# A change to a kernel

A Trainium2 kernel in raw Bass. Each change is traced through the code before it is run; then its result is given, and at the end why.

## The inputs

From the reference program:

~~~python
kernel_name = 'mk_xattn_ffn_d1_seqx_r8_0d9b15'
~~~

The reference program's inputs, by name, type and shape:

~~~text
x: float32 [32, 128, 128]
ctx_1024: float32 [32, 128, 128]
L0_xattn_Wq: float32 [128, 128]
L0_xattn_bq: float32 [128]
L0_xattn_Wk: float32 [128, 128]
L0_xattn_bk: float32 [128]
L0_xattn_Wv: float32 [128, 128]
L0_xattn_bv: float32 [128]
L0_xattn_Wo: float32 [128, 128]
L0_xattn_bo: float32 [128]
L0_ffn_Wr: float32 [128, 8]
L0_ffn_br: float32 [8]
L0_ffn_W1: float32 [8, 128, 512]
L0_ffn_b1: float32 [8, 512]
L0_ffn_W2: float32 [8, 512, 256]
L0_ffn_b2: float32 [8, 256]
L0_ffn_W3: float32 [8, 256, 128]
L0_ffn_b3: float32 [8, 128]
~~~

## The kernel

This version passes the check below. Parts that the changes do not touch are left out, as marked.

~~~python
import concourse.bass as bass
from concourse import mybir
from contextlib import ExitStack
F32 = mybir.dt.float32
F32R = mybir.dt.float32r
BF16 = mybir.dt.bfloat16
I32 = mybir.dt.int32
ALU = mybir.AluOpType
ACT = mybir.ActivationFunctionType
AX = mybir.AxisListType
P = 128
D = 128
NB = 32
NH = 16
DH = 8
NG = 4
NJ = 4
PAIRS = NB // 2
T = 2 * P
NE = 8
D1, D2 = 4 * D, 2 * D
EPS = 1e-5
SCALE = DH ** -0.5
TOKENS = NB * P
REGION = TOKENS + P
ROW = 2 * D + 1
NT = NB + NE - 1
WB = NE * REGION
NU = 3
NG6 = 2 * NU
WA = D1 + 2 * D + 6
C_ID, C_LT, C_ONE, C_MASK, C_FIRST, C_REGION, C_TRI, C_JT = 0, P, 2 * P, 3 * P, 3 * P + 4, 3 * P + 12, 3 * P + 20, 3 * P + 84
C_HALF = C_JT + NT
C_TOK = C_HALF + 2
C_ALL = C_TOK + NB
def build(nc, x, ctxT, wqT, wkT, wvT, woT, bqk, bv, bo, wr, br, wa, w2, b3, cst, tok, out):
    scratch = nc.dram_tensor("scratch", (WB + P, ROW), F32, kind="Internal").ap()
    ctx = ExitStack()
    with ctx:
        def sb(name, shape, dt=F32, where=ctx):
            return where.enter_context(nc.sbuf_tensor(name, shape, dt))
        def sem(name):
            return ctx.enter_context(nc.semaphore(name))
        C = sb("C", [P, C_ALL])
        Tok = sb("Tok", [P, NB], I32)
        LtOne = sb("LtOne", [P, 2, P], BF16)
        WqkT = sb("WqkT", [P, 2, D])
# ... lines 48 to 57 left out
        X = sb("X", [P, NB, D])
# ... lines 59 to 79 left out
        padrow = sb("padrow", [P, NE], I32)
        PadTile = sb("PadTile", [P, ROW])
        with ExitStack() as att:
            ctxs = sb("ctxs", [P, 2, T], where=att)
            xnT = sb("xnT", [P, T], where=att)
            HL = sb("HL", [P, 4, T], where=att)
            HLm = sb("HLm", [P, 3, NJ, T], where=att)
            Qst = sb("Qst", [P, 2, NG, T], where=att)
            Kbd = sb("Kbd", [P, 2, NG, NJ, T], where=att)
            Kst = sb("Kst", [P, 2, NG, T], where=att)
            Qbd = sb("Qbd", [P, 2, NG, NJ, T], where=att)
            Vst = sb("Vst", [P, 2, 2, 8, DH, 4], where=att)
            shiftT = sb("shiftT", [2 * NH, P], where=att)
            Ex = sb("Ex", [P, NG, NJ * P], where=att)
            OTs = sb("OTs", [P, 4 * P], where=att)
            On = sb("On", [P, D], where=att)
            OT = sb("OT", [P, P], where=att)
            x2T = sb("x2T", [P, T], where=att)
        with ExitStack() as ffn:
            cnt = sb("cnt", [P, NE], where=ffn)
# ... lines 100 to 109 left out
            G = sb("G", [P, 2 * NU, ROW], where=ffn)
            GT = sb("GT", [P, NU, P], where=ffn)
# ... lines 112 to 115 left out
            XB = sb("XB", [P, NU, D], where=ffn)
            OUT = sb("OUT", [P, NU, D], where=ffn)
        ps = [ctx.enter_context(nc.psum_tensor(f"bank{k}", [P, 512], F32)) for k in range(8)]
        psT, psS, psO, psD, psA, psM = ps[0:2], ps[2:4], ps[4], ps[5], ps[6], ps[7]
        ps1, ps2, psY, psX = ps[0:4], ps[4:6], ps[6], ps[7]
        S = {}
        for name in """x_in ctx_in0 ctx_in1 wqk_in wv_in wo_in small_in w_in tok_in
                const_zero lt_ready bd_zero
                ln_stats ln_rstd xn_ready xnT_ps xnT_sb v_ps v_sb qk_ps hi_ready lo_ready masked masked_act
                s_in kst_in qbd_in s_ps max_done shT_ps shT_sb shift_in
                st_ps exp_done pv_ps ot_sb d_ps on_ready e_ps oT_sb f_ps bias_added x2_ready x2n_ready
                ln2_stats ln2_rstd numbered x2T_ps x2T_sb lg_ps onehot_ready rk_ps pos_ready scattered
                c_ln c_shift c_norm c_ln2 c_lg0 c_lg c_pos c_tab base_ready
                tables pad_in passed
                g_ps g_sb w_ready l1_ps h1_ready l2_ps h2_ready l3_ps xb_ready y_ready""".split():
            S[name] = sem(name)
        for g in range(NG6):
            S[f"g_in{g}"] = sem(f"g_in{g}")
            S[f"stored{g}"] = sem(f"stored{g}")
        def apart(eng):
            eng.sem_inc(S["passed"], 1)
        TOTAL = {"x_in": 32}
        for names, total in (("xn_ready xnT_ps xnT_sb v_ps v_sb qk_ps lo_ready masked ln_stats ln_rstd", PAIRS),
                             ("ln2_stats ln2_rstd numbered x2n_ready x2T_ps x2T_sb lg_ps onehot_ready rk_ps pos_ready", PAIRS),
                             ("hi_ready", 2 * PAIRS), ("masked_act", 3 * PAIRS), ("bias_added c_lg0", PAIRS), ("s_in", 32 * PAIRS),
                             ("kst_in qbd_in", 48 * PAIRS), ("shift_in scattered", 16 * NB), ("s_ps st_ps exp_done max_done", 4 * NB),
                             ("c_shift pv_ps", 2 * NB), ("c_pos", 4 * PAIRS),
                             ("shT_ps shT_sb ot_sb d_ps on_ready e_ps oT_sb f_ps x2_ready", NB)):
            for name in names.split():
                TOTAL[name] = total
        def W(eng, name, value):
            if isinstance(value, int):
                value = min(value, TOTAL.get(name, value))
                if value <= 0:
                    return
            eng.wait_ge(S[name], value)
            if not isinstance(value, int) and eng in (nc.sync, nc.gpsimd):
                apart(eng)
        class Chain:
            def __init__(self, eng, name, turn, per):
                self.eng, self.name, self.base, self.per, self.k = eng, name, turn * per, per, 0
            def did(self, ins):
                self.k += 1
                assert self.k <= self.per, self.name
                ins.then_inc(S[self.name], 1)
            def again(self, alone=False):
                value = self.base + self.k
                self.eng.wait_ge(S[self.name], value)
                if alone and not isinstance(value, int):
                    apart(self.eng)
        FIRST, LAST = -3, PAIRS + 1
        def turns_of(eng, first, stop, by):
            return eng.Fori(first, stop - by + 1, by)
        def all_steps(eng, step):
            for i in range(FIRST, 3):
                step(i, i % 2)
            with turns_of(eng, 3, PAIRS - 3, 2) as i:
                step(i, 1)
                step(i + 1, 0)
            for i in range(PAIRS - 3, LAST + 1):
                step(i, i % 2)
        def on(i, shift, lo=0, hi=PAIRS):
            return not isinstance(i, int) or lo <= i + shift < hi
        def moved(eng, name, m, c):
            eng.wait_ge(S[f"{name}{c % NG6}"], 16 * (m + c // NG6 + 1))
            if not isinstance(m, int) and eng in (nc.sync, nc.gpsimd):
                apart(eng)
        def column(table, m, c):
            return table[0:1, c:c + 1] if isinstance(m, int) else table[0:1, bass.ds(NG6 * m + c, 1)]
        def all_tiles(eng, step, head, tail):
            for c in range(head):
                step(0, c)
            with eng.Fori(0, (NT - head - tail) // NG6) as m:
                for c in range(head, head + NG6):
                    step(m, c)
            for c in range(NT - tail, NT):
                step(0, c)
        block = ctx.enter_context(nc.Block())
        @block.sync
        def _(sp):
            sp.dma_start(X[:, 0:4, :], x[:, 0:4, :]).then_inc(S["x_in"], 16)
            sp.dma_start(C[:], cst).then_inc(S["small_in"], 16)
            sp.dma_start(WqkT[:, 0, :], wqT).then_inc(S["wqk_in"], 16)
            sp.dma_start(WqkT[:, 1, :], wkT).then_inc(S["wqk_in"], 16)
# ... lines 200 to 206 left out
            sp.dma_start(Tok[:], tok).then_inc(S["tok_in"], 16)
            sp.dma_start(X[:, 4:NB, :], x[:, 4:NB, :]).then_inc(S["x_in"], 16)
            def step(i, par):
                for k in range(2):
                    n = 2 * i + k
                    if not isinstance(i, int) or 0 <= n + 1 < NB:
                        b, kk = (par + k) % 2, 1 - k
                        W(sp, "shT_sb", n + 2)
                        W(sp, "st_ps", 4 * (n - 2))
                        sp.dma_start(Qbd[96:98, b, :, :, kk * P:(kk + 1) * P].rearrange("r g j t -> r (g j) t"),
                                     shiftT[:, :]).then_inc(S["shift_in"], 16)
                    if k == 0 and on(i, 3):
                        W(sp, "qk_ps", i + 2)
                        W(sp, "v_ps", i + 2)
                        sp.dma_start(ctxs[:, (par + 1) % 2, :], ctxT[:, (i + 3) * T:(i + 4) * T] if isinstance(i, int)
                                     else ctxT[:, bass.ds((i + 3) * T, T)]).then_inc(S[f"ctx_in{(par + 1) % 2}"], 16)
                    if k == 1 and on(i, 2):
                        W(sp, "masked", i + 3)
                        W(sp, "masked_act", 3 * (i + 3))
                        W(sp, "s_ps", 8 * (i + 1))
                        if isinstance(i, int) and i == -2:
                            sp.wait_ge(S["bd_zero"], 5)
                        sp.dma_start(Qst[0:32, par, :, :], HL[:, 0, :]).then_inc(S["s_in"], 16)
                        sp.dma_start(Kbd[0:32, par, :, :, :].rearrange("r g j t -> r g (j t)"),
                                     HLm[:, 2, :, :].rearrange("p j t -> p (j t)")).then_inc(S["s_in"], 16)
                        W(sp, "st_ps", 8 * (i + 1))
                        for s, part in enumerate((2, 3, 2)):
                            sp.dma_start(Kst[32 * s:32 * s + 32, par, :, :], HL[:, part, :]).then_inc(S["kst_in"], 16)
                        for s, part in enumerate((0, 0, 1)):
                            sp.dma_start(Qbd[32 * s:32 * s + 32, par, :, :, :].rearrange("r g j t -> r g (j t)"),
                                         HLm[:, part, :, :].rearrange("p j t -> p (j t)")).then_inc(S["qbd_in"], 16)
                if not isinstance(i, int):
                    return
                if i == -2:
                    sp.dma_start(WAll[:], wa).then_inc(S["w_in"], 16)
                    sp.dma_start(B3[:], b3).then_inc(S["w_in"], 16)
                if i == -1:
                    sp.dma_start(W2All[:], w2).then_inc(S["w_in"], 16)
# ... lines 245 to 248 left out
            for e in range(NE):
                r = sp.value_load(padrow[0:1, e:e + 1], min_val=0, max_val=WB - P)
                sp.dma_start(scratch[bass.ds(r, P), :], PadTile[:]).then_inc(S["pad_in"], 16)
            sp.wait_ge(S["scattered"], 16 * NB)
            sp.wait_ge(S["pad_in"], 16 * (NE + 1))
            sp.wait_ge(S["tables"], 3)
            def tile(m, c):
                if c >= NG6:
                    moved(sp, "stored", m, c - NG6)
                r = sp.value_load(column(trow_i, m, c), min_val=0, max_val=WB)
                sp.dma_start(G[:, c % NG6, :], scratch[bass.ds(r, P), :]).then_inc(S[f"g_in{c % NG6}"], 16)
# ... lines 260 to 263 left out
        def _(pe):
            mm = nc.tensor.matmul
            def a_transpose(i):
                W(pe, "xn_ready", i + 4)
                W(pe, "v_sb", i + 2)
                W(pe, "c_pos", 4 * (i - 1))
                for k in range(2):
                    ins = nc.tensor.transpose(psA[:, k * P:(k + 1) * P], xn[:, k, :], ident)
                ins.then_inc(S["xnT_ps"], 1)
            def ctx_here(p, par):
                W(pe, f"ctx_in{par}", 8 * p + 16 - 8 * par)
            def a_qk(i, par):
                ctx_here(i + 2, par)
                W(pe, "xnT_sb", i + 3)
                W(pe, "x2T_sb", i - 1)
                mm(psA[:, 0:T], WqkT[:, 0, :], xnT[:], start=True, stop=True)
                mm(psA[:, T:2 * T], WqkT[:, 1, :], ctxs[:, par, :], start=True, stop=True).then_inc(S["qk_ps"], 1)
            def a_values(i, par):
                ctx_here(i + 1, (par + 1) % 2)
                W(pe, "lo_ready", i + 3)
                W(pe, "x2T_sb", i - 1)
                W(pe, "xnT_sb", i + 3)
                for k in range(2):
                    ins = mm(psA[:, k * P:(k + 1) * P], ctxs[:, (par + 1) % 2, k * P:(k + 1) * P], WvT[:],
                             start=True, stop=True)
                return ins
            def scores(n, b, k, j):
                if j == 0 and k == 0:
                    W(pe, "s_in", 32 * (n // 2 + 1) if isinstance(n, int) else 16 * n + 32)
                W(pe, "max_done", 4 * n + j - 1)
                mm(psS[j % 2][:, :], Qst[:, b, j, k * P:(k + 1) * P].bitcast(F32R),
                   Kbd[:, b, j, :, k * P:(k + 1) * P].bitcast(F32R), start=True, stop=True).then_inc(S["s_ps"], 1)
            def scores_t(n, b, k, g):
                if g == 0:
                    if k == 0:
                        W(pe, "kst_in", 48 * (n // 2 + 1) if isinstance(n, int) else 24 * n + 48)
                        W(pe, "qbd_in", 48 * (n // 2 + 1) if isinstance(n, int) else 24 * n + 48)
                    W(pe, "shift_in", 16 * (n + 1))
                W(pe, "exp_done", 4 * n + g - 1)
                mm(psT[g % 2][:, :], Kst[:, b, g, k * P:(k + 1) * P].bitcast(F32R),
                   Qbd[:, b, g, :, k * P:(k + 1) * P].bitcast(F32R), start=True, stop=True).then_inc(S["st_ps"], 1)
            def weighted(n, b, k, rd):
                W(pe, "exp_done", 4 * n + 2 * rd + 2)
                if rd == 0:
                    W(pe, "ot_sb", n)
                for c in range(4):
                    u = 4 * rd + c
                    ins = mm(psO[32 * c:32 * c + 32, rd * T:(rd + 1) * T],
                             Vst[:, b, k, u, :, :].rearrange("p d j -> p (d j)"),
                             Ex[:, u // 2, (u % 2) * T:(u % 2 + 1) * T], start=True, stop=True,
                             tile_position=(0, 32 * c))
                ins.then_inc(S["pv_ps"], 1)
            def out_t(n):
                W(pe, "ot_sb", n + 1)
                W(pe, "oT_sb", n)
                for rd in range(2):
                    for j in range(2):
                        ins = nc.tensor.transpose(psD[:, j * T + rd * P:j * T + (rd + 1) * P],
                                                  OTs[:, rd * T + j * P:rd * T + (j + 1) * P], ident)
                ins.then_inc(S["d_ps"], 1)
            def step(i, par):
                for k in range(2):
                    n = 2 * i + k
                    b1 = (par + 1) % 2
                    exists = lambda s: not isinstance(i, int) or 0 <= n + s < NB
                    if exists(0):
                        scores_t(n, par, k, 0)
                        scores_t(n, par, k, 1)
                    if exists(-2):
                        W(pe, "oT_sb", n - 1)
                        W(pe, "shT_sb", n + 1)
                        mm(psM[:, 256:384], OT[:], WoT[:], start=True, stop=True).then_inc(S["f_ps"], 1)
                    if exists(2):
                        scores(n + 2, b1, k, 0)
                        scores(n + 2, b1, k, 1)
                    if k == 0 and on(i, -2):
                        W(pe, "x2T_sb", i - 1)
                        W(pe, "x2_ready", n - 1)
                        for kk in range(2):
                            ins = mm(psM[:, 384 + kk * NE:384 + (kk + 1) * NE], x2T[:, kk * P:(kk + 1) * P], Wr[:],
                                     start=True, stop=True)
                        ins.then_inc(S["lg_ps"], 1)
                    if k == 0 and on(i, 2):
                        a_qk(i, par)
                    if exists(1):
                        W(pe, "c_shift", 2 * (n + 2))
                        W(pe, "x2_ready", n - 1)
                        if k == 0:
                            W(pe, "c_lg0", i - 1)
                        nc.tensor.transpose(psM[0:2 * NH, 0:P], shift[:], ident).then_inc(S["shT_ps"], 1)
                    if exists(-1):
                        out_t(n - 1)
                    if exists(0):
                        weighted(n, par, k, 0)
                        scores_t(n, par, k, 2)
                        scores_t(n, par, k, 3)
                    if exists(2):
                        scores(n + 2, b1, k, 2)
                        scores(n + 2, b1, k, 3)
                    if k == 0 and on(i, 1):
                        a_values(i, par).then_inc(S["v_ps"], 1)
                    if k == 0 and on(i, -2):
                        W(pe, "onehot_ready", i - 1)
                        if not on(i, 1):
                            W(pe, "x2T_sb", i - 1)
                        lt, one = LtOne[:, 0, :], LtOne[:, 1, :]
                        mm(psA[:, 256:264], lt, onehot[:, 0, :], start=True, stop=True)
                        mm(psA[:, 264:272], lt, onehot[:, 1, :], start=True, stop=False)
                        mm(psA[:, 264:272], one, onehot[:, 0, :], start=False, stop=True)
                        mm(psA[:, 272:280], one, onehot[:, 0, :], start=True, stop=False)
                        mm(psA[:, 272:280], one, onehot[:, 1, :], start=False, stop=True).then_inc(S["rk_ps"], 1)
                    if k == 1 and on(i, 3):
                        a_transpose(i)
# ... lines 377 to 381 left out
                    if k == 1 and on(i, -1):
# ... lines 383 to 386 left out
                        for kk in range(2):
                            ins = nc.tensor.transpose(psA[:, kk * P:(kk + 1) * P], Row[:, b1, kk, D:2 * D], ident)
                        ins.then_inc(S["x2T_ps"], 1)
            pe.wait_ge(S["small_in"], 16)
            pe.wait_ge(S["wqk_in"], 48)
            pe.wait_ge(S["wv_in"], 32)
            pe.wait_ge(S["wo_in"], 64)
            pe.wait_ge(S["lt_ready"], 1)
            pe.wait_ge(S["bd_zero"], 5)
            all_steps(pe, step)
            pe.wait_ge(S["c_pos"], 4 * PAIRS)
            def load(m, c):
                moved(pe, "g_in", m, c)
                W(pe, "g_sb", NG6 * m + c)
                nc.tensor.transpose(psX[:, 0:P], G[:, c % NG6, D:2 * D], ident).then_inc(S["g_ps"], 1)
            def layer1(m, c):
                t, u, b = NG6 * m + c, c % NU, c % 2
                pe.wait_ge(S["g_sb"], t + 1)
                pe.wait_ge(S["w_ready"], t + 1)
                if c >= 2:
                    pe.wait_ge(S["h1_ready"], 4 * (t - 1))
                for f in range(4):
                    ins = mm(ps1[2 * b + f // 2][:, (f % 2) * P:(f % 2 + 1) * P], Ws[:, u, f * P:(f + 1) * P],
                             GT[:, u, :], start=True, stop=True)
                    if f % 2:
                        ins.then_inc(S["l1_ps"], 1)
            def layer2(m, c):
                t, u = NG6 * m + c, c % NU
                for h in range(2):
                    if c >= 1:
                        pe.wait_ge(S["h2_ready"], 2 * (t - 1) + h + 1)
                    for f in range(4):
                        if h == 0:
                            pe.wait_ge(S["h1_ready"], 4 * t + f + 1)
                        ins = mm(ps2[h][:, 0:P], W2s[:, u, f * D2 + h * P:f * D2 + (h + 1) * P],
                                 H1[:, u, f, :], start=(f == 0), stop=(f == 3))
                    ins.then_inc(S["l2_ps"], 1)
            def layer3(m, c):
                t, u = NG6 * m + c, c % NU
                W(pe, "y_ready", t)
                for h in range(2):
                    pe.wait_ge(S["h2_ready"], 2 * t + h + 1)
                    ins = mm(psY[:, 0:D], H2[:, u, h, :], Ws[:, u, D1 + h * D:D1 + (h + 1) * D],
                             start=(h == 0), stop=(h == 1))
                ins.then_inc(S["l3_ps"], 1)
            def turn(m, c):
                layer1(m, c)
                if c >= 2:
                    layer3(m, c - 2)
                if c + 1 < NT:
                    load(m, c + 1)
                if c >= 1:
                    layer2(m, c - 1)
# ... lines 440 to 445 left out
        def _(act):
            A = nc.scalar.activation
            def exponentials(n, g):
                W(act, "st_ps", 4 * n + g + 1)
                W(act, "pv_ps", 2 * (n - 1) + g // 2 + 1)
                A(Ex[:, g, :], psT[g % 2][:, :], ACT.Exp, scale=SCALE).then_inc(S["exp_done"], 1)
            def masks(i, first, stop):
                W(act, "lo_ready", i + 3)
                W(act, "qbd_in", 48 * (i + 2))
                for j in range(first, stop):
                    nc.scalar.mul(HLm[:, :, j, :], HL[:, 0:3, :],
                                  C[:, C_MASK + j:C_MASK + j + 1]).then_inc(S["masked_act"], 1)
            def step(i, par):
                for k in range(2):
                    n = 2 * i + k
                    b1 = (par + 1) % 2
                    exists = lambda s: not isinstance(i, int) or 0 <= n + s < NB
                    if exists(-1):
                        W(act, "pv_ps", 2 * n)
                        W(act, "d_ps", n - 1)
                        nc.scalar.copy(OTs[:], psO[:, :]).then_inc(S["ot_sb"], 1)
                    if exists(0):
                        exponentials(n, 0)
                        exponentials(n, 1)
                    if k == 0 and on(i, 2):
                        W(act, "qk_ps", i + 3)
                        W(act, "kst_in", 48 * (i + 2))
                        W(act, "s_in", 32 * (i + 2))
                        W(act, "masked", i + 2)
                        for q in range(2):
                            A(HL[:, 2 * q, :].bitcast(F32R), psA[:, q * T:(q + 1) * T], ACT.Identity,
                              bias=Bqk[:, q:q + 1]).then_inc(S["hi_ready"], 1)
                    if exists(1):
                        W(act, "shT_ps", n + 2)
                        W(act, "shift_in", 16 * (n + 1))
                        nc.scalar.copy(shiftT[:], psM[0:2 * NH, 0:P]).then_inc(S["shT_sb"], 1)
                    if k == 1 and on(i, 2):
                        masks(i, 3, 4)
                    if exists(0):
                        exponentials(n, 2)
                        exponentials(n, 3)
                    if k == 1 and on(i, 3):
                        W(act, "xnT_ps", i + 4)
                        W(act, "qk_ps", i + 3)
                        nc.scalar.copy(xnT[:], psA[:, 0:T]).then_inc(S["xnT_sb"], 1)
                    if k == 0 and on(i, 2):
                        masks(i, 1, 2)
                    if exists(-1):
                        W(act, "e_ps", n)
                        W(act, "f_ps", n - 1)
                        nc.scalar.copy(OT[:], psD[:, 0:P]).then_inc(S["oT_sb"], 1)
                    if k == 0 and on(i, 2):
                        masks(i, 2, 3)
                    if k == 1 and on(i, -1):
                        W(act, "x2T_ps", i)
                        W(act, "lg_ps", i - 1)
                        nc.scalar.copy(x2T[:], psA[:, 0:T]).then_inc(S["x2T_sb"], 1)
            act.wait_ge(S["small_in"], 16)
            act.wait_ge(S["wqk_in"], 48)
            all_steps(act, step)
            def transposed(m, c):
                t, u = NG6 * m + c, c % NU
                act.wait_ge(S["g_ps"], t + 1)
                if c >= NU:
                    act.wait_ge(S["l1_ps"], 2 * (t - NU + 1))
                nc.scalar.copy(GT[:, u, :], psX[:, 0:P]).then_inc(S["g_sb"], 1)
            def hidden1(m, c):
                t, u, b = NG6 * m + c, c % NU, c % 2
                for f in range(4):
                    if f % 2 == 0:
                        act.wait_ge(S["l1_ps"], 2 * t + f // 2 + 1)
                    if f == 0 and c >= NU:
                        act.wait_ge(S["l2_ps"], 2 * (t - NU + 1))
                    A(H1[:, u, f, :], ps1[2 * b + f // 2][:, (f % 2) * P:(f % 2 + 1) * P], ACT.Gelu,
                      bias=Ws[:, u, D1 + 2 * D + f:D1 + 2 * D + f + 1]).then_inc(S["h1_ready"], 1)
            def hidden2(m, c):
                t, u = NG6 * m + c, c % NU
                for h in range(2):
                    act.wait_ge(S["l2_ps"], 2 * t + h + 1)
                    if h == 0 and c >= NU:
                        act.wait_ge(S["l3_ps"], t - NU + 1)
                    A(H2[:, u, h, :], ps2[h][:, 0:P], ACT.Gelu,
                      bias=Ws[:, u, D1 + 2 * D + 4 + h:D1 + 2 * D + 5 + h]).then_inc(S["h2_ready"], 1)
            def turn(m, c):
                hidden1(m, c)
                if c + 1 < NT:
                    transposed(m, c + 1)
                if c >= 1:
                    hidden2(m, c - 1)
            act.wait_ge(S["tables"], 3)
            transposed(0, 0)
            all_tiles(act, turn, NU, NG6)
            hidden2(0, NT - 1)
        @block.vector
        def _(dve):
            V = nc.vector
            V.memset(Vst[:], 1.0).then_inc(S["bd_zero"], 1)
            V.memset(Kst[96:P, :, :, :], 1.0).then_inc(S["bd_zero"], 1)
            V.memset(Qbd[96:P, :, :, :, :], 0.0).then_inc(S["bd_zero"], 1)
            dve.wait_ge(S["small_in"], 16)
            V.tensor_copy(LtOne[:].rearrange("p a b -> p (a b)"), C[:, C_LT:C_LT + 2 * P]).then_inc(S["lt_ready"], 1)
            V.tensor_copy(base[:], C[:, C_REGION:C_REGION + NE]).then_inc(S["base_ready"], 1)
            dve.wait_ge(S["wqk_in"], 48)
            dve.wait_ge(S["wv_in"], 32)
            dve.wait_ge(S["wo_in"], 64)
            dve.wait_ge(S["bd_zero"], 5)
            def maxima(n, j):
                W(dve, "s_ps", 4 * n + j + 1)
                W(dve, "c_shift", 2 * n)
                V.tensor_reduce(negmax[:, 4 * j:4 * j + 4], psS[j % 2][:, :].rearrange("p (a b) -> p a b", b=P),
                                axis=AX.X, op=ALU.max, negate=True).then_inc(S["max_done"], 1)
            def token(m):
                return X[:, m, :] if isinstance(m, int) else X[:, bass.ds(m, 1), :].rearrange("p a b -> p (a b)")
            def slot(i, par, k):
                n = 2 * i + k
                b1 = (par + 1) % 2
                exists = lambda s: not isinstance(i, int) or 0 <= n + s < NB
                residual, nextmax, outputs = exists(-2), exists(2), exists(-1)
# ... lines 564 to 575 left out
                if residual:
                    W(dve, "f_ps", n - 1)
                    W(dve, "bias_added", i)
                    W(dve, "scattered", 32 * (i - 2))
                    V.tensor_tensor(x2, psM[:, 256:384], token(n - 2), op=ALU.add).then_inc(S["x2_ready"], 1)
                if values:
                    W(dve, "v_ps", i + 2)
                    W(dve, "rk_ps", i - 1)
                    W(dve, "pv_ps", 4 * i)
                    V.tensor_tensor(Vst[:, b1, :, :, :, 0:2].rearrange("p b u d j -> p b (u d) j"),
                                    psA[:, 0:T].rearrange("p (b c j) -> p b c j", b=2, j=2),
                                    Bv[:].rearrange("p (c j) -> p c j", j=2).unsqueeze(1).to_broadcast([P, 2, 64, 2]),
                                    op=ALU.add).then_inc(S["v_sb"], 1)
                if k == 1 and norm:
                    W(dve, "ln_rstd", p + 1)
# ... lines 591 to 597 left out
                if router:
                    W(dve, "lg_ps", q + 1)
                    V.tensor_tensor(logit[:], psM[:, 384:400].rearrange("p (k e) -> p k e", e=NE), both(Br[:]),
                                    op=ALU.add).then_inc(S["c_lg0"], 1)
                if residual:
                    dve.wait_ge(S["x2_ready"], n - 1)
# ... lines 604 to 633 left out
                if residual and k == 1:
                    ln2.again()
                    V.tensor_scalar(mv2[:, :, 1], mv2[:, :, 1], EPS, None, op0=ALU.add).then_inc(S["ln2_stats"], 1)
                if outputs:
                    nrm.again()
# ... lines 639 to 680 left out
                if k == 0 and norm:
                    ln.again()
                    V.tensor_scalar(mv[:, :, 1], mv[:, :, 1], EPS, None, op0=ALU.add).then_inc(S["ln_stats"], 1)
                if router:
                    W(dve, "rk_ps", q + 1)
# ... lines 686 to 695 left out
            def step(i, par):
                for k in range(2):
                    slot(i, par, k)
            all_steps(dve, step)
            tab = Chain(dve, "c_tab", 0, 13)
            def link(ins):
                tab.did(ins)
                tab.again()
# ... lines 704 to 718 left out
            link(V.scalar_tensor_tensor(tdone[:], texp[:], float(REGION), tdone[:], op0=ALU.mult, op1=ALU.add))
            V.tensor_scalar(wexp_i[:], texp[:], float(NE - 1), None, op0=ALU.min).then_inc(S["tables"], 1)
            V.tensor_scalar(trow_i[:], tdone[:], float(WB), None, op0=ALU.min).then_inc(S["tables"], 1)
            dve.wait_ge(S["tables"], 3)
            dve.wait_ge(S["w_in"], 48)
            def copy_weights(m, c):
                e = dve.value_load(column(wexp_i, m, c), min_val=0, max_val=NE - 1)
                if c >= NU:
                    dve.wait_ge(S["l3_ps"], NG6 * m + c - NU + 1)
                V.tensor_copy(Ws[:, c % NU, :], WAll[:, bass.ds(e, 1), :].rearrange("p a b -> p (a b)"))
                V.tensor_copy(W2s[:, c % NU, :], W2All[:, bass.ds(e, 1), :].rearrange("p a b -> p (a b)")
                              ).then_inc(S["w_ready"], 1)
            def result(m, c):
                t, u = NG6 * m + c, c % NU
                dve.wait_ge(S["l3_ps"], t + 1)
                dve.wait_ge(S["xb_ready"], t + 1)
                if c >= NU:
                    moved(dve, "stored", m, c - NU)
                V.tensor_tensor(OUT[:, u, :], psY[:, 0:D], XB[:, u, :], op=ALU.add).then_inc(S["y_ready"], 1)
            def turn(m, c):
                if c >= NU:
                    result(m, c - NU)
                copy_weights(m, c)
            all_tiles(dve, turn, NG6, NU)
            for c in range(NT - NU, NT):
                result(0, c)
        @block.gpsimd
        def _(pool):
            G_ = nc.gpsimd
            G_.memset(Qst[:], 0.0).then_inc(S["bd_zero"], 1)
            G_.memset(Kbd[:], 0.0).then_inc(S["bd_zero"], 1)
            G_.memset(PadTile[:], 0.0).then_inc(S["const_zero"], 1)
            pool.wait_ge(S["const_zero"], 1)
            G_.memset(PadTile[:, 2 * D:ROW].bitcast(I32), TOKENS).then_inc(S["const_zero"], 1)
            pool.wait_ge(S["small_in"], 16)
            pool.wait_ge(S["wo_in"], 64)
            pool.wait_ge(S["tok_in"], 16)
            pool.wait_ge(S["x_in"], 32)
            half = C[:, C_HALF:C_HALF + 2]
            def step(i, par):
                b1 = (par + 1) % 2
                if on(i, 2):
                    p = i + 2
                    W(pool, "xn_ready", p + 1)
                    for kk in range(2):
                        m = 2 * p + kk
                        src = X[:, m, :] if isinstance(m, int) else X[:, bass.ds(m, 1), :].rearrange("p a b -> p (a b)")
                        ins = G_.tensor_tensor(src, src, Bo[:], op=ALU.add)
                    ins.then_inc(S["bias_added"], 1)
                    W(pool, "lo_ready", i + 3)
                    W(pool, "qbd_in", 48 * (i + 2))
                    W(pool, "s_in", 32 * (i + 2))
                    G_.tensor_scalar(HLm[:, :, 0, :], HL[:, 0:3, :], C[:, C_MASK:C_MASK + 1], 0.0,
                                     op0=ALU.mult, op1=ALU.add).then_inc(S["masked"], 1)
                if on(i, 3):
                    W(pool, "ln_stats", i + 4)
                    W(pool, "xn_ready", i + 3)
                    G_.tensor_tensor(rstd[:], mv[:, :, 1], half, op=ALU.pow).then_inc(S["ln_rstd"], 1)
                if on(i, -2):
                    W(pool, "pos_ready", i - 1)
                    W(pool, "x2n_ready", i - 1)
                    W(pool, "numbered", i - 1)
                    W(pool, "x2T_ps", i - 1)
                    for kk in range(2):
                        G_.indirect_dma_start(
                            out=scratch, out_offset=bass.IndirectOffsetOnAxis(ap=pos[:, par, kk:kk + 1], axis=0),
                            in_=Row[:, par, kk, :], in_offset=None).then_inc(S["scattered"], 16)
                if on(i, -1):
                    q = i - 1
                    W(pool, "scattered", 32 * (i - 2))
                    for kk in range(2):
                        m = 2 * q + kk
                        srct = Tok[:, m:m + 1] if isinstance(m, int) else Tok[:, bass.ds(m, 1)]
                        ins = G_.tensor_copy(Row[:, b1, kk, 2 * D:ROW].bitcast(I32), srct)
                    ins.then_inc(S["numbered"], 1)
                    W(pool, "ln2_stats", i)
                    W(pool, "x2n_ready", q)
                    G_.tensor_tensor(rstd2[:], mv2[:, :, 1], half, op=ALU.pow).then_inc(S["ln2_rstd"], 1)
            all_steps(pool, step)
            W(pool, "tables", 3)
            pool.wait_ge(S["w_in"], 48)
            def residual(m, c):
                e = pool.value_load(column(wexp_i, m, c), min_val=0, max_val=NE - 1)
                moved(pool, "g_in", m, c)
                if c >= NU:
                    W(pool, "y_ready", NG6 * m + c - NU + 1)
                G_.tensor_tensor(XB[:, c % NU, :], G[:, c % NG6, 0:D],
                                 B3[:, bass.ds(e, 1), :].rearrange("p a b -> p (a b)"),
                                 op=ALU.add).then_inc(S["xb_ready"], 1)
            def store(m, c):
                W(pool, "y_ready", NG6 * m + c + 1)
                G_.indirect_dma_start(
                    out=out,
                    out_offset=bass.IndirectOffsetOnAxis(ap=G[:, c % NG6, 2 * D:ROW].bitcast(I32), axis=0),
                    in_=OUT[:, c % NU, :], in_offset=None, bounds_check=TOKENS - 1, oob_is_err=False
                ).then_inc(S[f"stored{c % NG6}"], 16)
            def turn(m, c):
                if c >= NU:
                    store(m, c - NU)
                residual(m, c)
# ... lines 819 to 823 left out
def kernel(**inputs):
# ... lines 825 to 838 left out
    w3 = a["L0_ffn_W3"].reshape(NE, 2, P, D).transpose(2, 0, 1, 3).reshape(P, NE, 2 * D)
    b1 = a["L0_ffn_b1"].reshape(NE, 4, P).transpose(2, 0, 1)
    b2 = a["L0_ffn_b2"].reshape(NE, 2, P).transpose(2, 0, 1)
    w2 = a["L0_ffn_W2"].reshape(NE, 4, P, D2).transpose(2, 0, 1, 3).reshape(P, NE, 4 * D2)
    p = np.arange(P)
    cst = np.zeros((P, C_ALL), f)
    cst[:, C_ID:C_ID + P] = np.eye(P)
    cst[:, C_LT:C_LT + P] = p[:, None] < p[None, :]
    cst[:, C_ONE:C_ONE + P] = 1
    cst[:, C_MASK:C_MASK + NJ] = ((p[:, None] >> 2) & 3) == np.arange(NJ)
    cst[:, C_FIRST:C_FIRST + NE] = NE - np.arange(NE)
    cst[:, C_REGION:C_REGION + NE] = REGION * np.arange(NE)
    cst[:, C_TRI:C_TRI + 64] = (np.arange(NE)[None, :] <= np.arange(NE)[:, None]).reshape(1, 64)
    cst[:, C_JT:C_JT + NT] = np.arange(NT)
    cst[:, C_HALF:C_HALF + 2] = -0.5
    arrays = {
        "x": a["x"].transpose(1, 0, 2),
# ... lines 856 to 873 left out
    aps = {k: nc.dram_tensor(f"in_{k}", v.shape, mybir.dt.from_np(v.dtype), kind="ExternalInput").ap()
           for k, v in arrays.items()}
    out = nc.dram_tensor("out", (TOKENS, D), F32, kind="ExternalOutput").ap()
# ... lines 877 to 880 left out
~~~

## The check

Each version is built for the chip and then run in the instruction-level simulator with its race detector on. The run must end, and the outputs must be finite and agree with the reference within bounds. A version can fail by a data race, a semaphore race, a deadlock, NaN or inf, wrong values, a read of memory that it has not written, or a refusal by the build. The simulator fills memory that was never written with NaN and refuses most reads of bytes that still belong to an earlier tile.

## Change 1, to the kernel above

~~~diff
--- before.py
+++ after.py
@@ -32,7 +32,8 @@
 C_ID, C_LT, C_ONE, C_MASK, C_FIRST, C_REGION, C_TRI, C_JT = 0, P, 2 * P, 3 * P, 3 * P + 4, 3 * P + 12, 3 * P + 20, 3 * P + 84
 C_HALF = C_JT + NT
 C_TOK = C_HALF + 2
-C_ALL = C_TOK + NB
+C_GROUP = C_TOK + NB
+C_ALL = C_GROUP + NG
 def build(nc, x, ctxT, wqT, wkT, wvT, woT, bqk, bv, bo, wr, br, wa, w2, b3, cst, tok, out):
     scratch = nc.dram_tensor("scratch", (WB + P, ROW), F32, kind="Internal").ap()
     ctx = ExitStack()
@@ -83,9 +84,8 @@
             ctxs = sb("ctxs", [P, 2, T], where=att)
             xnT = sb("xnT", [P, T], where=att)
             HL = sb("HL", [P, 4, T], where=att)
-            HLm = sb("HLm", [P, 3, NJ, T], where=att)
-            Qst = sb("Qst", [P, 2, NG, T], where=att)
-            Kbd = sb("Kbd", [P, 2, NG, NJ, T], where=att)
+            HLm = sb("HLm", [P, 2, 3, NJ, T], where=att)
+            Hg = sb("Hg", [P, 2, NG, T], where=att)
             Kst = sb("Kst", [P, 2, NG, T], where=att)
             Qbd = sb("Qbd", [P, 2, NG, NJ, T], where=att)
             Vst = sb("Vst", [P, 2, 2, 8, DH, 4], where=att)
@@ -122,7 +122,7 @@
         for name in """x_in ctx_in0 ctx_in1 wqk_in wv_in wo_in small_in w_in tok_in
                 const_zero lt_ready bd_zero
                 ln_stats ln_rstd xn_ready xnT_ps xnT_sb v_ps v_sb qk_ps hi_ready lo_ready masked masked_act
-                s_in kst_in qbd_in s_ps max_done shT_ps shT_sb shift_in
+                kst_in0 kst_in1 qbd_in0 qbd_in1 s_ps max_done shT_ps shT_sb shift_in
                 st_ps exp_done pv_ps ot_sb d_ps on_ready e_ps oT_sb f_ps bias_added x2_ready x2n_ready
                 ln2_stats ln2_rstd numbered x2T_ps x2T_sb lg_ps onehot_ready rk_ps pos_ready scattered
                 c_ln c_shift c_norm c_ln2 c_lg0 c_lg c_pos c_tab base_ready
@@ -137,8 +137,8 @@
         TOTAL = {"x_in": 32}
         for names, total in (("xn_ready xnT_ps xnT_sb v_ps v_sb qk_ps lo_ready masked ln_stats ln_rstd", PAIRS),
                              ("ln2_stats ln2_rstd numbered x2n_ready x2T_ps x2T_sb lg_ps onehot_ready rk_ps pos_ready", PAIRS),
-                             ("hi_ready", 2 * PAIRS), ("masked_act", 3 * PAIRS), ("bias_added c_lg0", PAIRS), ("s_in", 32 * PAIRS),
-                             ("kst_in qbd_in", 48 * PAIRS), ("shift_in scattered", 16 * NB), ("s_ps st_ps exp_done max_done", 4 * NB),
+                             ("hi_ready", 2 * PAIRS), ("masked_act", 3 * PAIRS), ("bias_added c_lg0", PAIRS),
+                             ("kst_in0 kst_in1 qbd_in0 qbd_in1", 24 * PAIRS), ("shift_in scattered", 16 * NB), ("s_ps st_ps exp_done max_done", 4 * NB),
                              ("c_shift pv_ps", 2 * NB), ("c_pos", 4 * PAIRS),
                              ("shT_ps shT_sb ot_sb d_ps on_ready e_ps oT_sb f_ps x2_ready", NB)):
             for name in names.split():
@@ -151,6 +151,8 @@
             eng.wait_ge(S[name], value)
             if not isinstance(value, int) and eng in (nc.sync, nc.gpsimd):
                 apart(eng)
+        def of_pair(eng, name, p, par, per):
+            W(eng, f"{name}{par}", per // 2 * (p + 2 - par))
         class Chain:
             def __init__(self, eng, name, turn, per):
                 self.eng, self.name, self.base, self.per, self.k = eng, name, turn * per, per, 0
@@ -223,18 +225,14 @@
                     if k == 1 and on(i, 2):
                         W(sp, "masked", i + 3)
                         W(sp, "masked_act", 3 * (i + 3))
-                        W(sp, "s_ps", 8 * (i + 1))
                         if isinstance(i, int) and i == -2:
-                            sp.wait_ge(S["bd_zero"], 5)
-                        sp.dma_start(Qst[0:32, par, :, :], HL[:, 0, :]).then_inc(S["s_in"], 16)
-                        sp.dma_start(Kbd[0:32, par, :, :, :].rearrange("r g j t -> r g (j t)"),
-                                     HLm[:, 2, :, :].rearrange("p j t -> p (j t)")).then_inc(S["s_in"], 16)
+                            sp.wait_ge(S["bd_zero"], 3)
                         W(sp, "st_ps", 8 * (i + 1))
                         for s, part in enumerate((2, 3, 2)):
-                            sp.dma_start(Kst[32 * s:32 * s + 32, par, :, :], HL[:, part, :]).then_inc(S["kst_in"], 16)
+                            sp.dma_start(Kst[32 * s:32 * s + 32, par, :, :], HL[:, part, :]).then_inc(S[f"kst_in{par}"], 16)
                         for s, part in enumerate((0, 0, 1)):
                             sp.dma_start(Qbd[32 * s:32 * s + 32, par, :, :, :].rearrange("r g j t -> r g (j t)"),
-                                         HLm[:, part, :, :].rearrange("p j t -> p (j t)")).then_inc(S["qbd_in"], 16)
+                                         HLm[:, par, part, :, :].rearrange("p j t -> p (j t)")).then_inc(S[f"qbd_in{par}"], 16)
                 if not isinstance(i, int):
                     return
                 if i == -2:
@@ -271,7 +269,7 @@
                     ins = nc.tensor.transpose(psA[:, k * P:(k + 1) * P], xn[:, k, :], ident)
                 ins.then_inc(S["xnT_ps"], 1)
             def ctx_here(p, par):
-                W(pe, f"ctx_in{par}", 8 * p + 16 - 8 * par)
+                of_pair(pe, "ctx_in", p, par, 16)
             def a_qk(i, par):
                 ctx_here(i + 2, par)
                 W(pe, "xnT_sb", i + 3)
@@ -287,17 +285,20 @@
                     ins = mm(psA[:, k * P:(k + 1) * P], ctxs[:, (par + 1) % 2, k * P:(k + 1) * P], WvT[:],
                              start=True, stop=True)
                 return ins
-            def scores(n, b, k, j):
+            def scores(p, b, k, j):
+                n = 2 * p + k
                 if j == 0 and k == 0:
-                    W(pe, "s_in", 32 * (n // 2 + 1) if isinstance(n, int) else 16 * n + 32)
+                    W(pe, "masked", p + 1)
+                    W(pe, "masked_act", 3 * (p + 1))
                 W(pe, "max_done", 4 * n + j - 1)
-                mm(psS[j % 2][:, :], Qst[:, b, j, k * P:(k + 1) * P].bitcast(F32R),
-                   Kbd[:, b, j, :, k * P:(k + 1) * P].bitcast(F32R), start=True, stop=True).then_inc(S["s_ps"], 1)
-            def scores_t(n, b, k, g):
+                mm(psS[j % 2][:, :], Hg[:, b, j, k * P:(k + 1) * P].bitcast(F32R),
+                   HLm[:, b, 2, :, k * P:(k + 1) * P].bitcast(F32R), start=True, stop=True).then_inc(S["s_ps"], 1)
+            def scores_t(i, b, k, g):
+                n = 2 * i + k
                 if g == 0:
                     if k == 0:
-                        W(pe, "kst_in", 48 * (n // 2 + 1) if isinstance(n, int) else 24 * n + 48)
-                        W(pe, "qbd_in", 48 * (n // 2 + 1) if isinstance(n, int) else 24 * n + 48)
+                        of_pair(pe, "kst_in", i, b, 48)
+                        of_pair(pe, "qbd_in", i, b, 48)
                     W(pe, "shift_in", 16 * (n + 1))
                 W(pe, "exp_done", 4 * n + g - 1)
                 mm(psT[g % 2][:, :], Kst[:, b, g, k * P:(k + 1) * P].bitcast(F32R),
@@ -327,15 +328,15 @@
                     b1 = (par + 1) % 2
                     exists = lambda s: not isinstance(i, int) or 0 <= n + s < NB
                     if exists(0):
-                        scores_t(n, par, k, 0)
-                        scores_t(n, par, k, 1)
+                        scores_t(i, par, k, 0)
+                        scores_t(i, par, k, 1)
                     if exists(-2):
                         W(pe, "oT_sb", n - 1)
                         W(pe, "shT_sb", n + 1)
                         mm(psM[:, 256:384], OT[:], WoT[:], start=True, stop=True).then_inc(S["f_ps"], 1)
                     if exists(2):
-                        scores(n + 2, b1, k, 0)
-                        scores(n + 2, b1, k, 1)
+                        scores(i + 1, b1, k, 0)
+                        scores(i + 1, b1, k, 1)
                     if k == 0 and on(i, -2):
                         W(pe, "x2T_sb", i - 1)
                         W(pe, "x2_ready", n - 1)
@@ -355,11 +356,11 @@
                         out_t(n - 1)
                     if exists(0):
                         weighted(n, par, k, 0)
-                        scores_t(n, par, k, 2)
-                        scores_t(n, par, k, 3)
+                        scores_t(i, par, k, 2)
+                        scores_t(i, par, k, 3)
                     if exists(2):
-                        scores(n + 2, b1, k, 2)
-                        scores(n + 2, b1, k, 3)
+                        scores(i + 1, b1, k, 2)
+                        scores(i + 1, b1, k, 3)
                     if k == 0 and on(i, 1):
                         a_values(i, par).then_inc(S["v_ps"], 1)
                     if k == 0 and on(i, -2):
@@ -392,7 +393,7 @@
             pe.wait_ge(S["wv_in"], 32)
             pe.wait_ge(S["wo_in"], 64)
             pe.wait_ge(S["lt_ready"], 1)
-            pe.wait_ge(S["bd_zero"], 5)
+            pe.wait_ge(S["bd_zero"], 3)
             all_steps(pe, step)
             pe.wait_ge(S["c_pos"], 4 * PAIRS)
             def load(m, c):
@@ -449,11 +450,12 @@
                 W(act, "st_ps", 4 * n + g + 1)
                 W(act, "pv_ps", 2 * (n - 1) + g // 2 + 1)
                 A(Ex[:, g, :], psT[g % 2][:, :], ACT.Exp, scale=SCALE).then_inc(S["exp_done"], 1)
-            def masks(i, first, stop):
+            def masks(i, par, first, stop):
                 W(act, "lo_ready", i + 3)
-                W(act, "qbd_in", 48 * (i + 2))
+                of_pair(act, "qbd_in", i, par, 48)
+                W(act, "s_ps", 8 * (i + 1))
                 for j in range(first, stop):
-                    nc.scalar.mul(HLm[:, :, j, :], HL[:, 0:3, :],
+                    nc.scalar.mul(HLm[:, par, :, j, :].bitcast(F32R), HL[:, 0:3, :],
                                   C[:, C_MASK + j:C_MASK + j + 1]).then_inc(S["masked_act"], 1)
             def step(i, par):
                 for k in range(2):
@@ -469,8 +471,7 @@
                         exponentials(n, 1)
                     if k == 0 and on(i, 2):
                         W(act, "qk_ps", i + 3)
-                        W(act, "kst_in", 48 * (i + 2))
-                        W(act, "s_in", 32 * (i + 2))
+                        of_pair(act, "kst_in", i + 1, (par + 1) % 2, 48)
                         W(act, "masked", i + 2)
                         for q in range(2):
                             A(HL[:, 2 * q, :].bitcast(F32R), psA[:, q * T:(q + 1) * T], ACT.Identity,
@@ -480,7 +481,7 @@
                         W(act, "shift_in", 16 * (n + 1))
                         nc.scalar.copy(shiftT[:], psM[0:2 * NH, 0:P]).then_inc(S["shT_sb"], 1)
                     if k == 1 and on(i, 2):
-                        masks(i, 3, 4)
+                        masks(i, par, 3, 4)
                     if exists(0):
                         exponentials(n, 2)
                         exponentials(n, 3)
@@ -489,13 +490,13 @@
                         W(act, "qk_ps", i + 3)
                         nc.scalar.copy(xnT[:], psA[:, 0:T]).then_inc(S["xnT_sb"], 1)
                     if k == 0 and on(i, 2):
-                        masks(i, 1, 2)
+                        masks(i, par, 1, 2)
                     if exists(-1):
                         W(act, "e_ps", n)
                         W(act, "f_ps", n - 1)
                         nc.scalar.copy(OT[:], psD[:, 0:P]).then_inc(S["oT_sb"], 1)
                     if k == 0 and on(i, 2):
-                        masks(i, 2, 3)
+                        masks(i, par, 2, 3)
                     if k == 1 and on(i, -1):
                         W(act, "x2T_ps", i)
                         W(act, "lg_ps", i - 1)
@@ -548,7 +549,6 @@
             dve.wait_ge(S["wqk_in"], 48)
             dve.wait_ge(S["wv_in"], 32)
             dve.wait_ge(S["wo_in"], 64)
-            dve.wait_ge(S["bd_zero"], 5)
             def maxima(n, j):
                 W(dve, "s_ps", 4 * n + j + 1)
                 W(dve, "c_shift", 2 * n)
@@ -745,8 +745,6 @@
         @block.gpsimd
         def _(pool):
             G_ = nc.gpsimd
-            G_.memset(Qst[:], 0.0).then_inc(S["bd_zero"], 1)
-            G_.memset(Kbd[:], 0.0).then_inc(S["bd_zero"], 1)
             G_.memset(PadTile[:], 0.0).then_inc(S["const_zero"], 1)
             pool.wait_ge(S["const_zero"], 1)
             G_.memset(PadTile[:, 2 * D:ROW].bitcast(I32), TOKENS).then_inc(S["const_zero"], 1)
@@ -765,10 +763,14 @@
                         src = X[:, m, :] if isinstance(m, int) else X[:, bass.ds(m, 1), :].rearrange("p a b -> p (a b)")
                         ins = G_.tensor_tensor(src, src, Bo[:], op=ALU.add)
                     ins.then_inc(S["bias_added"], 1)
+                    W(pool, "hi_ready", 2 * (i + 3))
+                    W(pool, "s_ps", 8 * (i + 1))
+                    for g in range(NG):
+                        G_.tensor_scalar(Hg[:, par, g, :].bitcast(F32R), HL[:, 0, :],
+                                         C[:, C_GROUP + g:C_GROUP + g + 1], 0.0, op0=ALU.mult, op1=ALU.add)
                     W(pool, "lo_ready", i + 3)
-                    W(pool, "qbd_in", 48 * (i + 2))
-                    W(pool, "s_in", 32 * (i + 2))
-                    G_.tensor_scalar(HLm[:, :, 0, :], HL[:, 0:3, :], C[:, C_MASK:C_MASK + 1], 0.0,
+                    of_pair(pool, "qbd_in", i, par, 48)
+                    G_.tensor_scalar(HLm[:, par, :, 0, :].bitcast(F32R), HL[:, 0:3, :], C[:, C_MASK:C_MASK + 1], 0.0,
                                      op0=ALU.mult, op1=ALU.add).then_inc(S["masked"], 1)
                 if on(i, 3):
                     W(pool, "ln_stats", i + 4)
@@ -846,6 +848,7 @@
     cst[:, C_LT:C_LT + P] = p[:, None] < p[None, :]
     cst[:, C_ONE:C_ONE + P] = 1
     cst[:, C_MASK:C_MASK + NJ] = ((p[:, None] >> 2) & 3) == np.arange(NJ)
+    cst[:, C_GROUP:C_GROUP + NG] = (p[:, None] & 3) == np.arange(NG)
     cst[:, C_FIRST:C_FIRST + NE] = NE - np.arange(NE)
     cst[:, C_REGION:C_REGION + NE] = REGION * np.arange(NE)
     cst[:, C_TRI:C_TRI + 64] = (np.arange(NE)[None, :] <= np.arange(NE)[:, None]).reshape(1, 64)
~~~

### Trace

1. Hunks in order.
- Constants: `C_GROUP = C_TOK + NB`, and `C_ALL` grows by four columns.
- SBUF: `HLm` gains a leading dimension of 2, `Qst` and `Kbd` go, and `Hg` [P, 2, NG, T] comes.
- Semaphores: `s_in` goes, and `kst_in` and `qbd_in` are split by parity. `TOTAL` follows, with 24 * 16 = 384 each.
- `of_pair` is a new helper.
- SP: the two Qst/Kbd copies and the `s_ps` wait go, `bd_zero` is awaited at 3, and the Kst/Qbd copies use the parity semaphores and `HLm[:, par, ...]`.
- PE: `ctx_here` is restated. `scores` takes a pair index, waits on `masked` and `masked_act`, and reads `Hg` and `HLm`. `scores_t` uses `of_pair`, and `bd_zero` is awaited at 3.
- ACT: `masks` takes `par`, waits on `qbd_in{par}` and `s_ps`, and writes as F32R. The HL write loses `s_in`.
- DVE: the `bd_zero` wait goes.
- Pool: two memsets go, and four Hg products come with waits on `hi_ready` and `s_ps`.
- Host: `cst` receives the group masks.

2. Does the product still mean the same? The old copy `Qst[0:32, par, :, :]` from `HL[:, 0, :]` flattened 128 rows into (r, g), so row p became r = p >> 2, g = p & 3. The new mask is `(p[:, None] & 3) == np.arange(NG)`. The j mask uses `(p >> 2) & 3`, which is r & 3. Contracting all 128 rows of Hg for g against HLm part 2 leaves exactly the rows with p & 3 = g, masked by j. Those are the 32 terms that Qst and Kbd held. Part 2 of HL is the high half of the keys, as Kbd had.

3. Shapes and coverage. The stationary operand is [128, 128] and the moving operand is [128, 4, 128], or 512 columns, one bank. All rows of Hg are written by four Pool instructions per pair. HLm j = 0 comes from Pool and j = 1, 2, 3 from ACT, so no byte is left NaN. The mask columns sit in `C`, and Pool and ACT both wait on `small_in` 16 first. No PSUM operand reaches Pool.

4. `of_pair` arithmetic: the value is per // 2 * (p + 2 - par). For kst at p = 0, par 0 it is 48. At p = 1, par 1 it is 48. At p = 2 it is 96, at p = 14 it is 384, and at p = 15, par 1 it is 384. At p = -1, par 1 it is 0, so W returns. For ctx, 8 * (p + 2 - par) equals the former 8p + 16 - 8par. In the loop the first body has odd i and par 1, and the second has even i and par 0, so the formula stays exact.

5. Can HL be overwritten too soon, now that `s_in` is gone? ACT at step i writes pair i+2 after `kst_in` of pair i+1 and `masked` i+2. The Hg reads of HL part 0 precede the HLm instruction that increments `masked`. The Trainium skill states that GpSimd is strict FIFO on each Q7 core and that an instruction completes when all eight cores are done, so that increment covers the four earlier Hg instructions. ACT's own mask reads are covered as well: SP issues the Kst copies only after `masked_act` 3 * (i+3), and ACT then waits for those copies.

6. Can Hg or HLm be overwritten while PE reads them? Buffer par at step i receives pair i+2 and last held pair i. Pair i is scored at step i-1, ending at `s_ps` 8 * (i+1). Pool waits `W(pool, "s_ps", 8 * (i + 1))` before Hg, and ACT waits the same value in `masks`. At i = 0 that is 8, both slots of pair 0; at i = 5 it is 48; at i = 13 it is 112. The other reader of HLm, the Qbd copy of pair i, is covered by `of_pair(..., "qbd_in", i, par, 48)` on both writers. Both readers are therefore released before the overwrite.

7. Does PE see finished data? `scores` with p = i + 1 waits `masked` p+1 and `masked_act` 3 * (p+1). Three ACT masks per pair make the count: for p = 0, 1 and 3; for p = 15, 16 and 48, equal to the totals. The buffer is b1 = (i+1) % 2, the one written at step p - 2 with the same parity.

8. Could two DMA generations share a semaphore count? Pair i+2's Qbd copies are issued after `masked` i+3, and that needs `qbd_in{par}` complete for pair i. Its Kst copies also follow `st_ps` 8 * (i+1), which PE reaches only after awaiting pair i's 48. One generation is in flight per semaphore, and each wait needs all three copies. The Trainium skill warns about two DMAs filling one count; here the thresholds require every outstanding increment.

9. Is there a cycle? ACT's first mask at step i waits for PE's step i-1 scores. It already follows `exponentials(n, 2)`, whose `st_ps` PE issues at step i after those scores, so nothing new blocks. PE at step i needs `masked_act` 3 * (i+2), finished by ACT at step i-1, k = 1; that needs only `s_ps` 8 * i, from PE's step i-2. Pool's `hi_ready` wait precedes a `lo_ready` wait that depended on the same ACT work. No loop closes.

10. `bd_zero` now has three increments, all DVE memsets. SP at i = -2 and PE wait for 3, so Kst and Qbd writes follow the memsets. DVE dropped its wait, which also covered its Vst memset against the later Vst write. That write waits on `v_ps`, which PE increments after its own `bd_zero` 3. The order remains transitive.

11. Overlay: att shrinks by 20 KiB (Qst 8 + Kbd 32 out, HLm +12, Hg +8), and the ffn tensors reuse its addresses, so late ffn tensors may now lie over Hg or Kst. G loads wait on `tables`, and weight copies follow it; DVE reaches `tables` after its last step's `rk_ps`, issued by PE after all `scores_t`. Reads of Kst and HLm are finished by then. The lines for early ffn tensors are left out, but att offsets through HL do not move.

12. F32R outputs: ACT already wrote `HL[...].bitcast(F32R)`, so its mask form is alike. Pool `tensor_scalar` with an F32R output is new; the Trainium skill does not say whether Pool takes it, and no printed line forbids it. The low part of Q is rounded too, but it feeds an F32R matmul and is itself a residual, so the loss is small. Uses of the old names in the left-out parts of kernel, slot and step cannot be seen.

13. No fault follows from the printed lines. The riskiest access is the overwrite of `Hg` and `HLm` two pairs later, closed by `W(pool, "s_ps", 8 * (i + 1))` and its ACT twin. The remaining doubt is a builder objection to Pool's F32R output. The forecast is a pass.

Verdict before the run: it passes the check (chance of passing: 82 in 100).

### Result

The version passed the check.

## Why change 1 passed

A near version failed with a semaphore race:

~~~text
SemaphoreRace: SP (I-88) increments semaphore 125:qbd_in from 48 to 64 and is not ordered after PE (I-733)'s wait for it >= 48, which can be met by SP (I-73) (incremented it to 16), SP (I-74) (incremented it to 32), SP (I-75) (incremented it to 48) and also by SP (I-74) (incremented it to 32), SP (I-75) (incremented it to 48) and this update: on hardware the wait may pass after either.
~~~

From that version to this one (the hunks that bear on the fault; 5 others are left out):

~~~diff
--- before.py
+++ after.py
@@ -123,5 +123,5 @@
                 const_zero lt_ready bd_zero
                 ln_stats ln_rstd xn_ready xnT_ps xnT_sb v_ps v_sb qk_ps hi_ready lo_ready masked masked_act
-                kst_in qbd_in s_ps max_done shT_ps shT_sb shift_in
+                kst_in0 kst_in1 qbd_in0 qbd_in1 s_ps max_done shT_ps shT_sb shift_in
                 st_ps exp_done pv_ps ot_sb d_ps on_ready e_ps oT_sb f_ps bias_added x2_ready x2n_ready
                 ln2_stats ln2_rstd numbered x2T_ps x2T_sb lg_ps onehot_ready rk_ps pos_ready scattered
@@ -152,4 +152,6 @@
             if not isinstance(value, int) and eng in (nc.sync, nc.gpsimd):
                 apart(eng)
+        def of_pair(eng, name, p, par, per):
+            W(eng, f"{name}{par}", per // 2 * (p + 2 - par))
         class Chain:
             def __init__(self, eng, name, turn, per):
@@ -228,8 +230,8 @@
                         W(sp, "st_ps", 8 * (i + 1))
                         for s, part in enumerate((2, 3, 2)):
-                            sp.dma_start(Kst[32 * s:32 * s + 32, par, :, :], HL[:, part, :]).then_inc(S["kst_in"], 16)
+                            sp.dma_start(Kst[32 * s:32 * s + 32, par, :, :], HL[:, part, :]).then_inc(S[f"kst_in{par}"], 16)
                         for s, part in enumerate((0, 0, 1)):
                             sp.dma_start(Qbd[32 * s:32 * s + 32, par, :, :, :].rearrange("r g j t -> r g (j t)"),
-                                         HLm[:, par, part, :, :].rearrange("p j t -> p (j t)")).then_inc(S["qbd_in"], 16)
+                                         HLm[:, par, part, :, :].rearrange("p j t -> p (j t)")).then_inc(S[f"qbd_in{par}"], 16)
                 if not isinstance(i, int):
                     return
@@ -292,9 +294,10 @@
                 mm(psS[j % 2][:, :], Hg[:, b, j, k * P:(k + 1) * P].bitcast(F32R),
                    HLm[:, b, 2, :, k * P:(k + 1) * P].bitcast(F32R), start=True, stop=True).then_inc(S["s_ps"], 1)
-            def scores_t(n, b, k, g):
+            def scores_t(i, b, k, g):
+                n = 2 * i + k
                 if g == 0:
                     if k == 0:
-                        W(pe, "kst_in", 48 * (n // 2 + 1) if isinstance(n, int) else 24 * n + 48)
-                        W(pe, "qbd_in", 48 * (n // 2 + 1) if isinstance(n, int) else 24 * n + 48)
+                        of_pair(pe, "kst_in", i, b, 48)
+                        of_pair(pe, "qbd_in", i, b, 48)
                     W(pe, "shift_in", 16 * (n + 1))
                 W(pe, "exp_done", 4 * n + g - 1)
@@ -450,5 +453,5 @@
             def masks(i, par, first, stop):
                 W(act, "lo_ready", i + 3)
-                W(act, "qbd_in", 48 * (i + 1))
+                of_pair(act, "qbd_in", i, par, 48)
                 W(act, "s_ps", 8 * (i + 1))
                 for j in range(first, stop):
@@ -767,5 +770,5 @@
                                          C[:, C_GROUP + g:C_GROUP + g + 1], 0.0, op0=ALU.mult, op1=ALU.add)
                     W(pool, "lo_ready", i + 3)
-                    W(pool, "qbd_in", 48 * (i + 1))
+                    of_pair(pool, "qbd_in", i, par, 48)
                     G_.tensor_scalar(HLm[:, par, :, 0, :].bitcast(F32R), HL[:, 0:3, :], C[:, C_MASK:C_MASK + 1], 0.0,
                                      op0=ALU.mult, op1=ALU.add).then_inc(S["masked"], 1)
~~~

The easiest place to break was the count behind PE's wait before `scores_t`. Double-buffering `HLm` lets pair i+1's Qbd copies start before pair i's have landed.

In the near version all pairs shared `qbd_in`, and ACT and Pool waited only `48 * (i + 1)`. At i = -1 that is 0, so nothing held pair 1's masks for pair 0's Qbd copies. I-73 to I-75 bring the count to 16, 32, 48 and are likely pair 0's three copies; I-88 is likely pair 1's first. PE's wait for 48 could be met by I-74, I-75 and I-88 with I-73 unfinished. The message states this rule; the Trainium skill's DMA page says the same of two DMAs in flight on one semaphore.

Here pair 1 counts on `S[f"qbd_in{par}"]` with par 1. The next increments on `qbd_in0` are pair 2's, issued at i = 0 after SP's `W(sp, "st_ps", 8 * (i + 1))`, which is 8. PE reaches 8 only after its wait for pair 0. ACT's and Pool's `of_pair` waits precede the `masked_act` and `masked` counts that SP awaits.

The earlier kernel was protected by the mask wait `48 * (i + 2)`: 48 at i = -1, so pair 0's copies were complete before pair 1's began.

On a chip. No chip run of this version is shown, and a pass in the simulator leaves that open.

The trace in hindsight. Step 8 decided it: one generation per semaphore, held by the mask waits and `st_ps`. Step 4's counts recount correctly (48, 48, 96, 384, 384, 0), as do step 6's 8, 48 and 112.

Step 9 is false in "that needs only `s_ps` 8 * i": `masks` at step i-1 also waits `lo_ready` i+2 and `qbd_in` for pair i-1. Neither adds a cycle, as the completed run shows.

Step 9's `lo_ready` dependence and step 11's `tables` order and early ffn tensors rest on left-out lines. The result settles, for this checker, step 12's doubt about Pool's F32R output and the left-out uses of old names. Step 12's rounding stayed within the bounds.

To carry over. When a buffer gains a second copy and the wait that serialised its DMAs is loosened, check whether the next pair's DMA can increment the same semaphore while ordered neither after the earlier pair's wait nor after the increments which that wait counts. With one semaphore per parity, find the line that orders the same-parity reuse after every wait on it, or after the increments which those waits count.
